# A change to a kernel

A Trainium2 kernel in raw Bass. Each change is traced through the code before it is run; then its result is given, and at the end why.

## The inputs

From the reference program:

~~~python
kernel_name = 'mk_macaron_d1_jaxref_r4_75b678'
_drawn_inputs = setup_inputs
def setup_inputs(seed: int=0):
    np.random.seed(seed)
    _w = jnp.asarray
    def _L0_attn_setup():
        import jax, jax.numpy as jnp
        import numpy as np
        D_MODEL = 256
        D_K = 256
        B = 4
        T = 512
        key = jax.random.key(seed)
        k_x, k_q, k_k, k_v = jax.random.split(key, 4)
        s = 1.0 / np.sqrt(D_MODEL)
        return {'x': jax.random.normal(k_x, (B, T, D_MODEL), dtype=jnp.float32), 'Wq': jax.random.normal(k_q, (D_MODEL, D_K), dtype=jnp.float32) * s, 'Wk': jax.random.normal(k_k, (D_MODEL, D_K), dtype=jnp.float32) * s, 'Wv': jax.random.normal(k_v, (D_MODEL, D_K), dtype=jnp.float32) * s}
    _L0_attn_in = _L0_attn_setup()
    def _L0_ffn_setup():
        import jax, jax.numpy as jnp
        import numpy as np
        BLOCK = 16
        _GRID = jnp.array([0.0, 0.5, 1.0, 1.5, 2.0, 3.0, 4.0, 6.0], dtype=jnp.float32)
        _MID = jnp.array([0.25, 0.75, 1.25, 1.75, 2.5, 3.5, 5.0], dtype=jnp.float32)
        def fp4_quant_dequant(x):
            shape = x.shape
            xb = x.reshape(shape[:-1] + (shape[-1] // BLOCK, BLOCK))
            scale = jnp.max(jnp.abs(xb), axis=-1, keepdims=True) / 6.0
            scale = jnp.maximum(scale, jnp.float32(1e-12))
            xn = xb / scale
            idx = jnp.searchsorted(_MID, jnp.abs(xn))
            q = _GRID[idx] * jnp.sign(xn) * scale
            return q.reshape(shape)
        def fp4_linear(x, w):
            xq = fp4_quant_dequant(x)
            wq = fp4_quant_dequant(w)
            return jnp.einsum('bsk,nk->bsn', xq, wq)
        key = jax.random.key(seed)
        k1, k2, k3, k4 = jax.random.split(key, 4)
        H, I = (256, 704)
        x = jax.random.normal(k1, (4, 1024, H), dtype=jnp.float32)
        w_gate = jax.random.normal(k2, (I, H), dtype=jnp.float32) * 0.02
        w_up = jax.random.normal(k3, (I, H), dtype=jnp.float32) * 0.02
        w_down = jax.random.normal(k4, (H, I), dtype=jnp.float32) * 0.02
        return {'x': x, 'w_gate': w_gate, 'w_up': w_up, 'w_down': w_down}
    _L0_ffn_in = _L0_ffn_setup()
    _d = {'L0_attn_x': _L0_attn_in['x'], 'L0_attn_Wq': _L0_attn_in['Wq'], 'L0_attn_Wk': _L0_attn_in['Wk'], 'L0_attn_Wv': _L0_attn_in['Wv'], 'L0_ffn_w_gate': _L0_ffn_in['w_gate'], 'L0_ffn_w_up': _L0_ffn_in['w_up'], 'L0_ffn_w_down': _L0_ffn_in['w_down']}
    _x0 = _d['L0_attn_x']
    _d['L0_attn_x'] = jax.random.normal(jax.random.fold_in(jax.random.key(seed), 1), (4, 2048, 256), dtype=_x0.dtype)
    del _x0
    return _d
def setup_inputs(seed=0):
    import zlib
    import numpy as np
    out = dict(_drawn_inputs(seed))
    spreads = {}
    factors = {}
    for name, (base, spread) in spreads.items():
        noise = np.random.default_rng([zlib.crc32(name.encode()), seed]).standard_normal(out[name].shape)
        drawn = base * np.exp(spread * noise) if base else spread * noise
        out[name] = jnp.asarray(drawn.astype(out[name].dtype))
    for name, factor in factors.items():
        out[name] = (out[name] * factor).astype(out[name].dtype)
    return out
~~~

## The kernel

This version passes the check below. Parts that the changes do not touch are left out, as marked.

~~~python
import concourse.bass as bass
from concourse import mybir
from contextlib import ExitStack
def macaron_block_kernel(nc, x_in, wq_in, wk_in, wv_in, wg_in, wu_in, wd_in, out):
    f32, f16, bf16, i32, i16 = (mybir.dt.float32, mybir.dt.float16, mybir.dt.bfloat16, mybir.dt.int32,
                                mybir.dt.int16)
    ALU, ACT, AX = mybir.AluOpType, mybir.ActivationFunctionType, mybir.AxisListType
    P = 128
    B, T, D = x_in.shape
    F = wg_in.shape[0]
    NT = B * T // P
    TB = T // P
    NP = NT // 2
    BL = 16
    XB, HB = D // BL, F // BL
    KT = D // P
    FT, FR = F // P, F % P
    RT = 2 * F // P
    GT = 4
# ... lines 20 to 22 left out
    SCALE_MIN = 1e-12
    SIXTH = 1.0 / 6.0
    Z_DOWN = D ** -0.5
    SPLIT9 = 2.0 ** 15 + 1.0
    CODE = 2.0 ** -14
# ... lines 28 to 31 left out
    X_UP, W_UP, Q_UP = 2.0 ** 10, 2.0 ** 13, 2.0 ** 3
# ... lines 33 to 35 left out
    Y_UP = 2.0 ** 6
    P_LN = 15.0 * 0.6931471805599453
    NEG = -3.0e38
    W_MIN, M_MIN = 2.0 ** -100, 2.0 ** -60
# ... lines 40 to 45 left out
    with ctx:
        def sb(name, shape, dt):
            return ctx.enter_context(nc.sbuf_tensor(name, shape, dt))
        def sem(name):
            return ctx.enter_context(nc.semaphore(name))
        x_sb = sb("x_sb", [P, NT * D], f32)
        wguT = sb("wguT", [P, 2, RT, KT, P], f16)
# ... lines 53 to 55 left out
        id16 = sb("id16", [P, P], f16)
        id32 = sb("id32", [P, P], f32)
        mask = sb("mask", [P, P], f32)
        cst = sb("cst", [P, 8], f32)
# ... lines 60 to 64 left out
        C_G, C_U, C_D, C_V, C_M = range(5)
# ... lines 66 to 68 left out
        def carve(cols, dt=f32):
            words = cols if dt in (f32, i32) else (cols + 1) // 2
            words += -words % 8
            v = arena[:, at[0]:at[0] + words]
            at[0] += words
            assert at[0] <= ARENA, at[0]
            return (v if dt == f32 else v.bitcast(dt))[:, 0:cols]
# ... lines 76 to 136 left out
        dn = carve(2 * F, i16)
        FW = F + FR
        dq16 = carve(2 * 2 * FW, f16).rearrange("p (l t f) -> p l t f", l=2, t=2)
        wq_raw, wk_raw, wv_raw = (carve(KT * D) for _ in range(3))
        wqT, wkT = (carve(KT * D) for _ in range(2))
        NB1, NB2 = RT * XB, 2 * HB
        wam, wsc, wri, wsp, wsd = (carve(NB1) for _ in range(5))
        wsh, wsl = (carve(NB1, f16) for _ in range(2))
        dam, dsc, dri, dsp, dsd = (carve(NB2) for _ in range(5))
        dsh, dsl = (carve(NB2, f16) for _ in range(2))
        am = carve(5)
        gam = carve(4)
        gpw = carve(4)
        gin = carve(4)
# ... lines 151 to 157 stand in the diff
        wy = carve(RT * D)
        ps = ctx.enter_context(nc.psum_tensor("ps", [P, 8, 512], f32))
        psf = ps.rearrange("p a c -> p (a c)")
        ps_gate, ps_up = ([psf[:, 1536 * u + F * k:1536 * u + F * (k + 1)] for u in range(2)] for k in range(2))
        GU_CUTS = (0, 512, 1024, 2 * F)
        ps_dn = [ps[:, 6 + u, 0:D] for u in range(2)]
        ps_m = ps[:, 7, :]
        ps_s = ps[:, 0:6, :].rearrange("p a c -> p (a c)")
        ps_o = ps[:, 6, 0:D]
        ps_a, ps_b = ps[:, 7, :], ps[:, 5, :]
# ... lines 168 to 175 stand in the diff
        w_tr, w_peak = sem("columns_transposed"), sem("column_maxima")
        d_qhi = sem("wd_q_hi")
        w_floor, w_pow, w_inv, w_cst = sem("w_floor"), sem("w_pow"), sem("w_inv"), sem("w_cst")
        w_s, w_rin, w_y, w_n, w_c, w_g, w_sp, w_sd, w_sh, w_sl, w_q = (
# ... lines 180 to 186 stand in the diff
        v_hi, m_floor = sem("wv_hi"), sem("m_floor")
        x_mean, x_sqs, x_ve, x_rstd, x_nr, x_z, x_amax, x_s, x_rin, x_sd, x_sh, x_sl, x_y, x_n, x_c, x_g, x_q = (
            sem("x_" + n) for n in ("mean", "squares", "var_eps", "rstd", "mean_rstd", "z", "amax", "scale", "rin", "sd",
                                    "shi", "slo", "y", "cells", "codes", "g", "q"))
        x_T = [sem(f"x_T{k}_landed") for k in range(2)]
        g_mm, u_mm = sem("gate_product"), sem("up_product")
# ... lines 193 to 196 left out
        h_T = [sem(f"h_T{k}_landed") for k in range(4)]
# ... lines 198 to 200 left out
        aux_mm, aux_hi, aux_lo = sem("aux_product"), sem("aux_hi"), sem("aux_lo")
        s_mm, s_mask, s_cmax, s_max, s_bias = (sem(n) for n in ("scores", "scores_masked", "chunk_max", "scores_max", "exp_bias"))
        p_exp, p_hi, p_lo = sem("exp_done"), sem("prob_hi"), sem("prob_lo")
        pT_hi, pT_lo = ({c: sem(f"prob_{n}_landed_{c}") for c in P_CAP} for n in ("hi", "lo"))
        z_T, pv = sem("z_T_landed"), sem("pv_product")
        o_rec, o_fac, o_add = sem("rowsum_inverse"), sem("out_factor"), sem("attention_added")
        keys_z, keys_v = sem("keys_z_copied"), sem("keys_v_copied")
# ... lines 208 to 224 stand in the diff
        X_SLOT = (7, 9, 11, 13)
        FIRST, END = LAG, TB + LAG
# ... lines 227 to 266 left out
        x_dram = x_in.rearrange("b (t p) d -> p (b t) d", p=P)
# ... lines 268 to 276 left out
        def sp_h_T(n, w):
# ... lines 278 to 280 left out
            nc.sync.dma_start_transpose(hT[w].rearrange("p (c r) -> p c r", r=P), hq[w % 2]).then_inc(h_T[w], 16)
        def sp_pair(gp, odd, first=False, x2=True, free=None):
            if not first:
                sp_h_T(gp * 2 - 1, (2 * odd - 1) % 4)
            if x2:
                sp_x_T(gp + 2, odd)
# ... lines 287 to 296 stand in the diff
                nc.sync.wait_ge(w_q, 2 * k + pl + 1)
                c0 = pl * RT * D
                nc.sync.dma_start_transpose(wguT[:, pl, t0:t1].rearrange("p t k c -> p (t k) c"),
                                            wq16[:, c0 + t0 * D:c0 + t1 * D]).then_inc(w_T[k], 16)
# ... lines 301 to 329 left out
        def sp_p_T(b, i, pl):
# ... lines 331 to 333 left out
                nc.sync.wait_ge(pv, before(b, i) + 1)
# ... lines 335 to 359 stand in the diff
                for pl, c0, c1, w in ((0, 0, FW, WD_HI), (1, 0, FW, WD_LO), (0, FR, F, WD_HI_SHIFTED)):
                    sp.dma_start_transpose(wdT[:, w:w + (c1 - c0) // P, t * P:(t + 1) * P], dq16[:, pl, t, c0:c1]
                                           ).then_inc(d_T, 16)
            sp_x_T(2, 0)
# ... lines 364 to 369 stand in the diff
                    sp_h_T(2 * k, 2 * k % 4)
# ... lines 371 to 461 left out
        def pool_pair(gp, odd, x3=True, x4=True, z1=False):
# ... lines 463 to 474 left out
        def _(pool):
# ... lines 476 to 486 left out
            for v in (id16[:], id32[:]):
                g.affine_select(out=v, in_=v, compare_op=ALU.not_equal, fill=1.0, base=0, pattern=[[-1, P]],
                                channel_multiplier=1)
# ... lines 490 to 495 stand in the diff
            pool_x_y(2)
# ... lines 497 to 524 left out
        def act_x_mean(q, p, par):
            if isinstance(q, int) and q >= 2:
                nc.scalar.wait_ge(x_nr, q - 1)
            for t in range(2):
                i = nc.scalar.activation(xjunk[t], x_sb[:, bass.ds((p * 2 + t) * D, D)], ACT.Copy, scale=-1.0 / D,
                                         accum_out=xnm[par][:, t:t + 1])
            i.then_inc(x_mean, 1)
        def act_x_squares(q, p, par):
# ... lines 533 to 537 left out
            for t in range(2):
                i = nc.scalar.activation(xjunk[2 + t], x_sb[:, bass.ds((p * 2 + t) * D, D)], ACT.Square,
                                         bias=xnm[par][:, t:t + 1], accum_out=xsq[par][:, t:t + 1])
            i.then_inc(x_sqs, 1)
        def act_x_z(q, p):
# ... lines 543 to 547 left out
            for t in range(2):
                i = nc.scalar.activation(xz[:, t * D:(t + 1) * D], x_sb[:, bass.ds((p * 2 + t) * D, D)], ACT.Identity,
                                         bias=col(xnr, t), scale=col(xr, t))
            i.then_inc(x_z, 1)
        def act_x_n(q):
            nc.scalar.wait_ge(x_y, q + 1)
            if not isinstance(q, int) or q >= 1:
                nc.scalar.wait_ge(x_c, q)
            nc.scalar.activation(xn, xy, ACT.Copy, scale=CELLS / (CODE * Z_DOWN), bias=-0.5).then_inc(x_n, 1)
        def act_silu(n, u):
            nc.scalar.wait_ge(g_mm, n + 1)
            if not isinstance(n, int) or n >= 2:
                nc.scalar.wait_ge(h_h, n - 1)
            nc.scalar.activation(sg[u], ps_gate[u], ACT.Silu,
                                 scale=cst[:, C_G:C_G + 1]).then_inc(h_silu, 1)
# ... lines 563 to 567 left out
        def act_h_c(n, u):
# ... lines 569 to 571 left out
            nc.scalar.activation(hc[u], hn[u], ACT.Copy, scale=0.25 * CODE, bias=0.125 * CODE).then_inc(h_c, 1)
        def act_h_fc(gp, odd):
# ... lines 574 to 576 left out
            nc.scalar.activation(hfc[odd], hpw, ACT.Identity, scale=cst[:, C_D:C_D + 1]).then_inc(h_fc, 1)
        def act_x_c(q):
# ... lines 579 to 586 stand in the diff
                act_h_n(a - 1, 1)
            if x4:
                act_x_mean(gp + 4, p + 4, odd)
# ... lines 590 to 616 left out
        def aux_src(u, bank=ps_a):
            return bank if u < KT else bank.rearrange("p (t d) -> p t d", d=D)
        def act_aux_hi(a, u, slot, par, bank=ps_a):
# ... lines 620 to 668 left out
        def _(act):
            def w_n_part(k):
                nt, r, _ = w_views(k)
                act.wait_ge(w_y, k + 1)
                nc.scalar.activation(wn[:, r].rearrange("p (t j b) -> p t j b", j=BL, b=XB),
                                     wy[:, r].rearrange("p (t b j) -> p t j b", j=BL, b=XB), ACT.Copy, scale=CELLS,
                                     bias=-0.5).then_inc(w_n, 1)
            def w_c_part(k):
                _, r, _ = w_views(k)
# ... lines 678 to 713 stand in the diff
                if first == ATTENTION:
                    act_attention(act)
                    continue
# ... lines 717 to 737 stand in the diff
                    if not first and k == NP - 3:
# ... lines 739 to 746 left out
        V = nc.vector
        def dve_x_amax(q):
            V.wait_ge(x_z, q + 1)
            V.tensor_reduce(xam.rearrange("p (t b) -> p t b", t=2), xz.rearrange("p (t b j) -> p t b j", t=2, j=BL),
                            axis=AX.X, op=ALU.max, apply_absolute_value=True).then_inc(x_amax, 1)
        def dve_x_s(q):
            V.wait_ge(x_amax, q + 1)
            V.tensor_scalar(xs, xam, X_S, SCALE_MIN / CODE, ALU.mult, ALU.max).then_inc(x_s, 1)
        def dve_x_rin(q):
            V.wait_ge(x_s, q + 1)
            V.reciprocal(xri, xs).then_inc(x_rin, 1)
        def dve_x_y(q):
            V.wait_ge(x_rin, q + 1)
            V.tensor_tensor(xy.rearrange("p (t j b) -> p t b j", t=2, j=BL),
                            xz.rearrange("p (t b j) -> p t b j", t=2, j=BL),
                            xri.rearrange("p (t b) -> p t b", t=2).unsqueeze(3).to_broadcast([P, 2, XB, BL]),
                            ALU.mult).then_inc(x_y, 1)
        def dve_x_sd(q):
            V.wait_ge(x_s, q + 1)
            V.scalar_tensor_tensor(xsd, xs, SPLIT9, xs, ALU.mult, ALU.subtract).then_inc(x_sd, 1)
        def dve_x_sh(q):
            V.wait_ge(x_sd, q + 1)
            V.scalar_tensor_tensor(xsh, xs, SPLIT9, xsd, ALU.mult, ALU.subtract).then_inc(x_sh, 1)
        def dve_x_sl(q):
            V.wait_ge(x_sh, q + 1)
            V.tensor_tensor(xsl, xs, xsh, ALU.subtract).then_inc(x_sl, 1)
        def dve_x_c(q):
            V.wait_ge(x_n, q + 1)
            V.tensor_scalar(xc, xn, 0.25 * CODE, 0.125 * CODE, ALU.mult, ALU.add).then_inc(x_c, 1)
        def dve_x_g(q):
            V.wait_ge(x_c, q + 1)
            V.tensor_scalar(xc.bitcast(i16), xc.bitcast(i16), ROUND_CODE, ROUND_CODE, ALU.add, ALU.subtract
                            ).then_inc(x_g, 1)
        def dve_x_q(q, pl, done=None):
# ... lines 781 to 791 left out
        def dve_h(n, u):
            V.wait_ge(u_mm, n + 1)
            V.wait_ge(h_silu, n + 1)
            if not isinstance(n, int) or n >= 2:
                V.wait_ge(h_y, n - 1)
            V.scalar_tensor_tensor(h[u], ps_up[u], cst[:, C_U:C_U + 1], sg[u], ALU.mult, ALU.mult).then_inc(h_h, 1)
# ... lines 798 to 801 left out
        def dve_h_s(n, u):
            V.wait_ge(h_amax, n + 1)
            V.tensor_scalar(hs[u], ham[u], SIXTH, SCALE_MIN, ALU.mult, ALU.max).then_inc(h_s, 1)
        def dve_h_rin(n, u):
            V.wait_ge(h_s, n + 1)
            V.reciprocal(hri[u], hs[u]).then_inc(h_rin, 1)
# ... lines 808 to 837 left out
        def dve_h_q(gp, u, landed):
# ... lines 839 to 842 left out
            V.tensor_tensor(hq[u].rearrange("p (l j b) -> p l j b", l=2, j=BL),
                            hc[u].rearrange("p (j b) -> p j b", j=BL).unsqueeze(1).to_broadcast([P, 2, BL, HB]),
                            hsp2.rearrange("p (l u b) -> p l u b", l=2, u=2)[:, :, u].unsqueeze(2
                            ).to_broadcast([P, 2, BL, HB]), ALU.mult).then_inc(h_q, 1)
        def dve_res(gp, odd, u, tile):
            V.wait_ge(d_mm, 2 * gp + u + 1)
            V.wait_ge(h_fc, gp + 1)
            xs_ = x_sb[:, bass.ds(tile * D, D)]
            V.scalar_tensor_tensor(xs_, ps_dn[u], hfc[odd][:, u:u + 1], xs_, ALU.mult, ALU.add).then_inc(res, 1)
        def dve_last_add(i):
# ... lines 853 to 859 stand in the diff
            if start is None:
                dve_res(gp - 2, odd, 0, p * 2 - 4)
# ... lines 862 to 923 left out
        def dve_aux_lo(a, u, slot, par, bank=ps_a):
# ... lines 925 to 987 left out
        def dve_attention(dve):
# ... lines 989 to 994 left out
            for s in range(FIRST, END - 2):
                dve_slot(B - 1, s, last=True)
# ... lines 997 to 1017 stand in the diff
                V.tensor_scalar(wn[:, r].bitcast(f16), wn[:, r], 0.25 * CODE, 0.125 * CODE, ALU.mult, ALU.add
                                ).then_inc(w_c, 1)
            def w_grid(k):
                _, r, _ = w_views(k)
                dve.wait_ge(w_c, k + 1)
                V.tensor_scalar(wn[:, r], wn[:, r], ROUND_CODE, ROUND_CODE, ALU.add, ALU.subtract).then_inc(w_g, 1)
            def w_q_part(k):
# ... lines 1025 to 1053 stand in the diff
            def d_planes(pl, sc, done):
                V.tensor_tensor(dq16[:, pl, :, 0:F].rearrange("p t (j b) -> p t j b", j=BL),
                                dn.bitcast(f16).rearrange("p (t j b) -> p t j b", t=2, j=BL),
                                sc.rearrange("p (t b) -> p t b", t=2).unsqueeze(2).to_broadcast([P, 2, BL, HB]),
# ... lines 1058 to 1165 stand in the diff
                dve.wait_ge(m_pow, 1)
                V.tensor_scalar(min_.bitcast(i32), mpw.bitcast(i32), -1, INV_BITS, ALU.mult, ALU.add).then_inc(m_inv, 1)
                V.tensor_scalar(cst[:, C_M:C_M + 1], mpw, 1.0 / (X_UP * Y_UP) / D ** 0.5, None, ALU.mult)
# ... lines 1169 to 1176 left out
            for first in PHASES:
# ... lines 1178 to 1180 left out
                if first:
                    for i in (TB - 2, TB - 1):
                        dve.wait_ge(pT_hi[color(i)], landed(B - 1, i))
                        dve.wait_ge(pT_lo[color(i)], landed(B - 1, i))
                if first:
                    dve_h(2 * first, 0)
                    dve_h_amax(2 * first, 0)
# ... lines 1188 to 1199 stand in the diff
                for k in range(NP - 6, NP):
# ... lines 1201 to 1213 left out
                for j in range(3, 0, -1):
                    dve_res(first + NP - (j + 1) // 2, j <= 2, j % 2, NT - j)
                    if not first:
                        for u in {3: (0, 1), 2: (2, 3)}.get(j, ()):
# ... lines 1218 to 1242 stand in the diff
                if c == 2:
                    i.then_inc(u_mm, 1)
        def pe_pair(gp, qd, par, start=None):
            for u in range(2):
                n, k = 2 * gp + u, None if start is None else 2 * start + u
                pe_gate_up(gp, qd, par, u, k)
                if k == 4:
                    if gp < NP:
                        nc.tensor.wait_ge(d_T, 96)
                        nc.tensor.wait_ge(m_floor, 1)
                    else:
                        nc.tensor.wait_ge(o_add, NT + 1)
# ... lines 1255 to 1261 stand in the diff
            steps = [(kt, xl, wl) for kt in range(KT) for xl, wl in ((0, 0), (0, 1), (1, 0))]
            for s, (kt, xl, wl) in enumerate(steps):
                i = nc.tensor.matmul(psf[:, 1536 * u + lo:1536 * u + hi], xv[:, u, xl, kt, :], wguT[:, wl, lo // P:hi // P, kt, :],
# ... lines 1265 to 1343 left out
        def pe_attention(pe):
# ... lines 1345 to 1349 left out
            for s in range(FIRST, END):
# ... lines 1351 to 1355 left out
                if s == END - 2:
                    pe_gate_up(NP + 1, NP // 2, 1, 1, 3)
# ... lines 1358 to 1366 stand in the diff
                nc.tensor.matmul(peak_all(r), ones[0:1, :], peak[r][0:1, 0:PEAKS[r][0]], start=True, stop=True
# ... lines 1368 to 1373 stand in the diff
                    for k in range(KT):
# ... lines 1375 to 1400 stand in the diff
                    pe_pair(i * 2 + (first + 4), i + (first // 2 + 2), 0)
# ... lines 1402 to 1409 left out
                if not first:
                    pe_aux(1, 1, NS - 1, ps_a0[1])
# ... lines 1412 to 1418 stand in the diff
_INS = ["L0_attn_x", "L0_attn_Wq", "L0_attn_Wk", "L0_attn_Wv", "L0_ffn_w_gate", "L0_ffn_w_up", "L0_ffn_w_down"]
# ... lines 1420 to 1434 left out
~~~

## The check

Each version is built for the chip and then run in the instruction-level simulator with its race detector on. The run must end, and the outputs must be finite and agree with the reference within bounds. A version can fail by a data race, a semaphore race, a deadlock, NaN or inf, wrong values, a read of memory that it has not written, or a refusal by the build. The simulator fills memory that was never written with NaN and refuses most reads of bytes that still belong to an earlier tile. The race detector takes semaphore waits and drains, with what follows from them, as order. Queue order serves between TensorE's matmuls and transposes, except in the row-tile case below; on another engine it does not order a compute instruction's write after an earlier compute instruction's read, whatever the distance. It also counts as data races, when nothing orders them, two engines on one PSUM bank and 32-partition quadrant, reads included; two matmuls from different row tiles of one tiling mode into one bank and quadrant; and two Pool instructions in which different Q7 cores both read or both write the same 16 partitions, the cores being counted from each operand's start partition. A wait on an engine's compute instruction covers its earlier compute instructions. Most reads of SBUF or PSUM bytes last written under another tensor's name are refused, padding included.

## Change 1, to the kernel above

~~~diff
--- before.py
+++ after.py
@@ -151,7 +151,7 @@
         gup = carve(4)
         mam, mgm, mpw, min_, mup = (carve(1) for _ in range(5))
         ones = carve(P)
-        peak = [carve(2) for _ in range(3)]
+        peak = [carve(2) for _ in range(4)]
         assert at[0] <= keys_end
         at[0] = keys_end
         w_raw = carve(RT * D)
@@ -168,8 +168,8 @@
         ps_a0 = [ps[:, k, :] for k in (1, 2, 4, 5)]
         ld_gate, ld_mid, ld_up, ld_down, ld_q, ld_k, ld_v = (
             sem(f"loaded_{n}") for n in ("gate", "gate_and_up", "up", "down", "q", "k", "v"))
-        X_PARTS = [(0, GT), (GT, TB)] + [(b * TB, (b + 1) * TB) for b in range(1, B)]
-        ld_x = [sem(f"loaded_x{k}") for k in range(len(X_PARTS))]
+        ld_gate_b = sem("loaded_gate_second_part")
+        ld_x = [sem(f"loaded_x{k}") for k in range(4)]
         consts_made = sem("consts_made")
         id_zeroed = sem("id_zeroed")
         w_amax, w_col, w_gmax = sem("w_amax"), sem("w_col"), sem("w_gmax")
@@ -180,7 +180,7 @@
             sem("w_" + n) for n in ("scale", "rin", "y", "cells", "codes", "g", "sp", "sd", "shi", "slo", "q"))
         d_amax, d_s, d_rin, d_y, d_n, d_c, d_g, d_sp, d_sd, d_sh, d_sl, d_q = (
             sem("wd_" + n) for n in ("amax", "scale", "rin", "y", "cells", "codes", "g", "sp", "sd", "shi", "slo", "q"))
-        w_T, d_T = [sem(f"w_T{k}_landed") for k in range(2)], sem("wd_T_landed")
+        w_T, d_T = [sem(f"w_T{k}_landed") for k in range(3)], sem("wd_T_landed")
         qk_tr, qk_ev, m_done, m_amax, m_pow, m_inv, m_up, m_hi, m_lo = (
             sem("m_" + n) for n in ("qk_transposed", "qk_evacuated", "product", "amax", "pow", "inv", "up",
                                     "hi", "lo"))
@@ -208,17 +208,17 @@
         stored = sem("stored")
         def blocks(v, tiles, n):
             return v.rearrange("p (t j b) -> p t b j", t=tiles, j=BL)
-        W_PIECES = ((0, FT), (FT, RT))
+        W_PIECES = ((0, 4), (4, 8), (8, RT))
         def w_views(k):
             t0, t1 = W_PIECES[k]
             a, b, c0, c1 = t0 * D, t1 * D, t0 * XB, t1 * XB
             return t1 - t0, slice(a, b), slice(c0, c1)
-        PEAKS = ((2, 4, 3), (2, 6, 2), (1, 6, 1))
-        def peak_row(r):
-            n, bank, columns = PEAKS[r]
-            return ps[0:1, bank, 0:columns * P]
+        PEAKS = ((1, 4, 2, slice(0, P + FR)), (1, 3, 2, slice(FR, 2 * P)), (2, 6, 2, slice(0, 2 * P)),
+                 (1, 6, 1, slice(0, P)))
+        def peak_row(r, columns):
+            return ps[0:1, PEAKS[r][1], columns]
         def peak_all(r):
-            n, bank, columns = PEAKS[r]
+            n, bank, columns, _ = PEAKS[r]
             return ps[:, bank, columns * P:columns * P + n]
         def col(v, c, rows=P):
             return v[0:rows, c:c + 1]
@@ -287,10 +287,9 @@
             if free is not None:
                 nc.sync.wait_ge(pv, free)
             sp_h_T(gp * 2, 2 * odd)
-        def sp_load_x(eng, k):
-            t0, t1 = X_PARTS[k]
-            eng.dma_start(x_sb[:, t0 * D:t1 * D].rearrange("p (t d) -> p t d", d=D),
-                          x_dram[:, t0:t1, :]).then_inc(ld_x[k], 16)
+        def load_x(eng, p):
+            eng.dma_start(x_sb[:, p * 2 * D:(p + 1) * 2 * D].rearrange("p (t d) -> p t d", d=D),
+                          x_dram[:, p * 2:(p + 1) * 2, :]).then_inc(ld_x[p if p < 2 else 2 + p % 2], 16)
         def sp_w_T(k):
             t0, t1 = W_PIECES[k]
             for pl in range(2):
@@ -335,25 +334,32 @@
             nc.sync.dma_start_transpose(pT[c][pl][:, 0:i + 1, :], pq[i % 2][pl][:, 0:w]).then_inc((pT_hi, pT_lo)[pl][c], 16)
         wr = w_raw.rearrange("p (t k) -> p t k", k=D)
         G1 = FT * P
-        def sp_load_gate(eng):
-            eng.dma_start(wr[:, 0:FT, :], wg_in[0:G1, :].rearrange("(t p) k -> p t k", p=P)).then_inc(ld_gate, 16)
-            eng.dma_start(wr[0:FR, FT, :], wg_in[G1:F, :]).then_inc(ld_mid, 16)
-        def act_load_up(eng):
-            eng.dma_start(wr[:, FT + 1:RT, :], wu_in[P - FR:F, :].rearrange("(t p) k -> p t k", p=P)).then_inc(ld_up, 16)
-            eng.dma_start(wr[FR:P, FT, :], wu_in[0:P - FR, :]).then_inc(ld_mid, 16)
+        def sp_load_gate(sp):
+            for t0, t1, ld in ((0, 3, ld_gate), (3, FT, ld_gate_b)):
+                sp.dma_start(wr[:, t0:t1, :], wg_in[t0 * P:t1 * P, :].rearrange("(t p) k -> p t k", p=P)).then_inc(ld, 16)
+            sp.dma_start(wr[0:FR, FT, :], wg_in[G1:F, :]).then_inc(ld_mid, 16)
+        def act_load_up(act):
+            act.dma_start(wr[FR:P, FT, :], wu_in[0:P - FR, :]).then_inc(ld_mid, 16)
+            act.dma_start(wr[:, FT + 1:RT, :], wu_in[P - FR:F, :].rearrange("(t p) k -> p t k", p=P)).then_inc(ld_up, 16)
         @block.sync
         def _(sp):
             sp_load_gate(sp)
-            sp_load_x(sp, 0)
+            for dst, src, ld in ((wq_raw, wq_in, ld_q), (wk_raw, wk_in, ld_k)):
+                sp.dma_start(dst.rearrange("p (t k) -> p t k", t=KT),
+                             src.rearrange("(t p) k -> p t k", p=P)).then_inc(ld, 16)
             sp.dma_start(d_raw.rearrange("p (t k) -> p t k", t=2),
                          wd_in.rearrange("(t p) k -> p t k", p=P)).then_inc(ld_down, 16)
-            for dst, src, ld in ((wq_raw, wq_in, ld_q), (wk_raw, wk_in, ld_k), (wv_raw, wv_in, ld_v)):
-                sp.dma_start(dst.rearrange("p (t k) -> p t k", t=KT),
-                             src.rearrange("(t p) k -> p t k", p=P)).then_inc(ld, 16)
+            sp.dma_start(wv_raw.rearrange("p (t k) -> p t k", t=KT),
+                         wv_in.rearrange("(t p) k -> p t k", p=P)).then_inc(ld_v, 16)
+            load_x(sp, 2)
+            load_x(sp, 3)
             sp_w_T(0)
             sp_x_T(0, 0)
             sp_w_T(1)
+            sp_w_T(2)
             sp_x_T(1, 1)
+            load_x(sp, 4)
+            load_x(sp, 5)
             sp.wait_ge(d_qhi, 2)
             sp.wait_ge(d_q, 2)
             for t in range(2):
@@ -364,6 +370,8 @@
             for k in range(NP):
                 if k < NP - 2:
                     sp_pair(k, k % 2, first=(k == 0), x2=(k > 0))
+                    if k + 6 < NP:
+                        load_x(sp, k + 6)
                 else:
                     sp_h_T(2 * k - 1, (2 * k - 1) % 4)
                     sp_z_T(k - (NP - 2))
@@ -490,6 +498,7 @@
             g.affine_select(out=mask[:], in_=mask[:], compare_op=ALU.is_ge, fill=NEG, base=0, pattern=[[-1, P]],
                             channel_multiplier=1).then_inc(consts_made, 1)
             pool_x_rstd(0, 0)
+            pool_x_y(0)
             pool_x_rstd(1, 1)
             pool_x_y(1)
             pool_x_rstd(2, 0)
@@ -579,8 +588,10 @@
             nc.scalar.wait_ge(x_n, q + 1)
             nc.scalar.wait_ge(x_q, q)
             nc.scalar.activation(xc, xn, ACT.Copy, scale=0.25 * CODE, bias=0.125 * CODE).then_inc(x_c, 1)
-        def act_pair(gp, p, odd, start=None, x2=True, x3=True, x4=True, z1=False):
+        def act_pair(gp, p, odd, start=None, x2=True, x3=True, x4=True, z1=False, loaded=None):
             a = 2 * gp
+            if loaded is not None:
+                nc.scalar.wait_ge(ld_x[2 + odd], loaded)
             if not (isinstance(gp, int) and gp == 0):
                 act_silu(a, 0)
             if start != 0:
@@ -678,36 +689,44 @@
                 act.wait_ge(w_n, k + 1)
                 nc.scalar.activation(wn[:, r].bitcast(f16), wn[:, r], ACT.Copy, scale=0.25 * CODE, bias=0.125 * CODE
                                      ).then_inc(w_c, 1)
+            load_x(act, 0)
             act_load_up(act)
+            load_x(act, 1)
             act.wait_ge(consts_made, 1)
             act_load_table(ACT.Silu)
             act.wait_ge(ld_x[0], 16)
             act_x_mean(0, 0, 0)
             act_x_squares(0, 0, 0)
-            sp_load_x(act, 1)
             act_x_z(0, 0)
             w_n_part(0)
-            sp_load_x(act, 2)
-            w_n_part(1)
+            act.wait_ge(ld_x[1], 16)
+            act_x_mean(1, 1, 1)
+            act_x_squares(1, 1, 1)
             act_x_n(0)
+            act_x_c(0)
             for e, dst in enumerate((wqT, wkT)):
                 act.wait_ge(qk_tr, e + 1)
                 nc.scalar.activation(dst, ps[:, 5 + e, :], ACT.Copy).then_inc(qk_ev, 1)
+            act_x_z(1, 1)
+            w_n_part(1)
             act.wait_ge(w_c, 1)
             w_c_part(1)
-            act_x_mean(1, 1, 1)
-            act_x_squares(1, 1, 1)
-            act_x_z(1, 1)
-            act.wait_ge(ld_x[1], 16)
+            w_n_part(2)
+            w_c_part(2)
+            act_x_n(1)
+            act.wait_ge(ld_x[2], 16)
             act_x_mean(2, 2, 0)
+            act_x_c(1)
             act_x_squares(2, 2, 0)
-            act_x_n(1)
             act_x_z(2, 2)
+            act_silu(0, 0)
             act.wait_ge(d_y, 1)
             nc.scalar.activation(dn.rearrange("p (t j b) -> p t j b", t=2, j=BL),
                                  dy.rearrange("p (t b j) -> p t j b", t=2, j=BL), ACT.Copy, scale=CELLS, bias=-0.5
                                  ).then_inc(d_n, 1)
-            act_silu(0, 0)
+            act.wait_ge(d_n, 1)
+            nc.scalar.activation(dn.bitcast(f16), dn, ACT.Copy, scale=0.25 * CODE, bias=0.125 * CODE).then_inc(d_c, 1)
+            act.wait_ge(ld_x[3], 16)
             act_x_mean(3, 3, 1)
             act_x_squares(3, 3, 1)
             for first in PHASES:
@@ -717,21 +736,11 @@
                 if first:
                     act_load_table(ACT.Silu)
                     act.wait_ge(p_lo, NT)
-                act_pair(first, 0, 0, start=0)
-                act_pair(first + 1, 1, 1, start=1)
-                if first:
-                    with act.Fori(0, (NP - 6) // 2) as i:
-                        act_pair(i * 2 + (first + 2), i * 2 + 2, 0)
-                        act_pair(i * 2 + (first + 3), i * 2 + 3, 1)
-                else:
-                    for part in range(2, len(X_PARTS)):
-                        p0, p1 = 2 if part == 2 else TB // 2 * (part - 1) - 4, TB // 2 * part - 4
-                        if part + 1 < len(X_PARTS):
-                            sp_load_x(act, part + 1)
-                        act.wait_ge(ld_x[part], 16)
-                        with act.Fori(0, (p1 - p0) // 2) as i:
-                            act_pair(i * 2 + p0, i * 2 + p0, 0)
-                            act_pair(i * 2 + (p0 + 1), i * 2 + (p0 + 1), 1)
+                act_pair(first, 0, 0, start=0, loaded=None if first else 32)
+                act_pair(first + 1, 1, 1, start=1, loaded=None if first else 32)
+                with act.Fori(0, (NP - 6) // 2) as i:
+                    act_pair(i * 2 + (first + 2), i * 2 + 2, 0, loaded=None if first else i * 16 + 48)
+                    act_pair(i * 2 + (first + 3), i * 2 + 3, 1, loaded=None if first else i * 16 + 48)
                 for k in range(NP - 4, NP):
                     act_pair(first + k, k, k % 2, x2=(k < NP - 2), x3=(k < NP - 3), x4=(k < NP - 4),
                              z1=(not first and k == NP - 1))
@@ -853,7 +862,8 @@
             dve_attention_add((B - 1) * TB + i, i, ((B - 1) * TB + i) * D)
         def dve_pair(gp, qd, p, odd, start=None, x2=True, x3=True, end=False, adds=False):
             a = 2 * gp
-            dve_h_rin(a, 0)
+            if start != 0 or gp != 0:
+                dve_h_rin(a, 0)
             if x2:
                 dve_x_sh(gp + 2)
             dve_h(a + 1, 1)
@@ -997,21 +1007,43 @@
         @block.vector
         def _(dve):
             dve.wait_ge(id_zeroed, 1)
-            def w_amax_part(k):
-                _, r, c = w_views(k)
-                V.tensor_reduce(wam[:, c], w_raw[:, r].rearrange("p (b j) -> p b j", j=BL), axis=AX.X, op=ALU.max,
-                                apply_absolute_value=True).then_inc(w_amax, 1)
+            def w_amax_part(t0, t1):
+                V.tensor_reduce(wam[:, t0 * XB:t1 * XB], w_raw[:, t0 * D:t1 * D].rearrange("p (b j) -> p b j", j=BL),
+                                axis=AX.X, op=ALU.max, apply_absolute_value=True).then_inc(w_amax, 1)
+            PARTS = (slice(0, W_PIECES[0][1] * XB), slice(W_PIECES[0][1] * XB, NB1))
+            SCALED = (slice(0, (FT + 1) * XB), slice((FT + 1) * XB, NB1))
+            def w_scale(n):
+                c = SCALED[n]
+                dve.wait_ge(w_amax, (2, 3)[n])
+                V.tensor_scalar(wsc[:, c], wam[:, c], SIXTH, SCALE_MIN, ALU.mult, ALU.max).then_inc(w_s, 1)
+            def w_rinv(n):
+                c = SCALED[n]
+                dve.wait_ge(w_s, n + 1)
+                V.reciprocal(wri[:, c], wsc[:, c]).then_inc(w_rin, 1)
+            def w_diff(n):
+                c = PARTS[n]
+                dve.wait_ge(w_sp, (1, 5)[n])
+                V.scalar_tensor_tensor(wsd[:, c], wsp[:, c], SPLIT9, wsp[:, c], ALU.mult, ALU.subtract).then_inc(w_sd, 1)
+            def w_hi(n):
+                c = PARTS[n]
+                dve.wait_ge(w_sd, n + 1)
+                V.scalar_tensor_tensor(wsh[:, c], wsp[:, c], SPLIT9, wsd[:, c], ALU.mult, ALU.subtract).then_inc(w_sh, 1)
+            def w_lo(n):
+                c = PARTS[n]
+                dve.wait_ge(w_sh, n + 1)
+                V.tensor_tensor(wsl[:, c], wsp[:, c], wsh[:, c], ALU.subtract).then_inc(w_sl, 1)
             def w_y_part(k):
                 _, r, c = w_views(k)
                 nb = c.stop - c.start
+                dve.wait_ge(w_rin, 1 if k == 0 else 2)
                 V.tensor_tensor(wy[:, r].rearrange("p (b j) -> p b j", j=BL),
                                 w_raw[:, r].rearrange("p (b j) -> p b j", j=BL),
                                 wri[:, c].unsqueeze(2).to_broadcast([P, nb, BL]), ALU.mult).then_inc(w_y, 1)
             def find_peaks(r):
-                n = PEAKS[r][0]
-                dve.wait_ge(w_tr, (3, 5, 6)[r])
-                V.tensor_reduce(peak[r][0:1, 0:n], peak_row(r).rearrange("p (n c) -> p n c", n=n), axis=AX.X, op=ALU.max
-                                ).then_inc(w_peak, 1)
+                n, _, _, columns = PEAKS[r]
+                dve.wait_ge(w_tr, (2, 4, 6, 7)[r])
+                V.tensor_reduce(peak[r][0:1, 0:n], peak_row(r, columns).rearrange("p (n c) -> p n c", n=n), axis=AX.X,
+                                op=ALU.max).then_inc(w_peak, 1)
             def w_code(k):
                 _, r, _ = w_views(k)
                 dve.wait_ge(w_n, k + 1)
@@ -1025,29 +1057,37 @@
                 nt, r, c = w_views(k)
                 dve.wait_ge(w_g, k + 1)
                 for pl, sc, done in ((0, wsh, w_sh), (1, wsl, w_sl)):
-                    dve.wait_ge(done, 1)
+                    dve.wait_ge(done, 1 if k == 0 else 2)
                     c0 = pl * RT * D
                     V.tensor_tensor(
                         wq16[:, c0 + r.start:c0 + r.stop].rearrange("p (t j b) -> p t j b", j=BL, b=XB),
                         wn[:, r].bitcast(f16).rearrange("p (t j b) -> p t j b", j=BL, b=XB),
                         sc[:, c].rearrange("p (t b) -> p t b", b=XB).unsqueeze(2).to_broadcast([P, nt, BL, XB]),
                         ALU.mult).then_inc(w_q, 1)
-            def w_norm(m):
-                c = slice(2 * m, 2 * m + 2)
+            def norm_columns(m):
+                return (slice(0, 1), slice(1, 2), slice(2, 4))[m]
+            def norm_floor(m):
                 dve.wait_ge(w_gmax, m + 1)
-                V.tensor_scalar(gam[:, c], peak_all(m), W_MIN, None, ALU.max).then_inc(w_floor, 1)
+                V.tensor_scalar(gam[:, norm_columns(m)], peak_all(m), W_MIN, None, ALU.max).then_inc(w_floor, 1)
+            def norm_pow(m):
+                c = norm_columns(m)
                 dve.wait_ge(w_floor, m + 1)
                 V.tensor_scalar(gpw[:, c].bitcast(i32), gam[:, c].bitcast(i32), EXP_BITS, None, ALU.bitwise_and
                                 ).then_inc(w_pow, 1)
+            def norm_inv(m):
+                c = norm_columns(m)
                 dve.wait_ge(w_pow, m + 1)
                 V.tensor_scalar(gin[:, c].bitcast(i32), gpw[:, c].bitcast(i32), -1, INV_BITS, ALU.mult, ALU.add
                                 ).then_inc(w_inv, 1)
-                for k, f in (((C_G, 1.0 / Q_UP), (C_U, 1.0 / Q_UP)), ((C_D, 0.5 / Q_UP), (C_V, 1.0 / Y_UP)))[m]:
-                    V.tensor_scalar(cst[:, k:k + 1], gpw[:, k:k + 1], f, None, ALU.mult)
+            def norm_factors(m):
+                c = norm_columns(m)
                 dve.wait_ge(w_inv, m + 1)
-                for k in (2 * m, 2 * m + 1):
+                for k in range(c.start, c.stop):
                     i = V.tensor_scalar(gup[:, k:k + 1], gin[:, k:k + 1], W_UP if k == 3 else Q_UP / CODE, None, ALU.mult)
                 i.then_inc(w_cst, 1)
+                for k, f in (((C_G, 1.0 / Q_UP),), ((C_U, 1.0 / Q_UP),), ((C_D, 0.5 / Q_UP), (C_V, 1.0 / Y_UP)))[m]:
+                    V.tensor_scalar(cst[:, k:k + 1], gpw[:, k:k + 1], f, None, ALU.mult)
+            def normed(m):
                 dve.wait_ge(w_cst, m + 1)
             def column_peak(k, v):
                 V.tensor_reduce(am[:, k:k + 1], v, axis=AX.X, op=ALU.max, apply_absolute_value=True).then_inc(w_col, 1)
@@ -1058,108 +1098,126 @@
                                 ALU.mult).then_inc(done, 1)
                 dve.wait_ge(done, 1)
                 V.tensor_copy(dq16[:, pl, :, F:FW], dq16[:, pl, :, 0:FR]).then_inc(done, 1)
+            def m_scale():
+                dve.wait_ge(w_gmax, 4)
+                V.tensor_scalar(mgm, peak_all(3), M_MIN, None, ALU.max).then_inc(m_floor, 1)
             gt = FT * XB
+            a_end = W_PIECES[0][1] * XB
             dve.wait_ge(ld_gate, 16)
-            w_amax_part(0)
-            dve.wait_ge(w_amax, 1)
+            w_amax_part(0, 3)
+            dve.wait_ge(ld_gate_b, 16)
+            dve.wait_ge(ld_mid, 32)
+            w_amax_part(3, FT + 1)
+            dve.wait_ge(w_amax, 2)
+            w_scale(0)
             column_peak(0, wam[:, 0:gt])
-            dve.wait_ge(ld_mid, 32)
-            dve.wait_ge(ld_up, 16)
-            w_amax_part(1)
-            dve.wait_ge(w_amax, 2)
             column_peak(1, wam[:, gt:gt + XB])
-            column_peak(2, wam[:, gt + XB:NB1])
-            V.tensor_scalar(wsc, wam, SIXTH, SCALE_MIN, ALU.mult, ALU.max).then_inc(w_s, 1)
-            dve.wait_ge(w_s, 1)
-            V.reciprocal(wri, wsc).then_inc(w_rin, 1)
-            dve.wait_ge(w_rin, 1)
+            w_rinv(0)
             w_y_part(0)
+            dve_x_amax(0)
             find_peaks(0)
-            dve_x_amax(0)
             dve_x_s(0)
             dve_x_rin(0)
-            w_y_part(1)
-            w_norm(0)
-            dve_x_y(0)
-            for n, (r, c, k) in enumerate(((slice(0, P), slice(0, gt), 0), (slice(0, FR), slice(gt, gt + XB), 0),
-                                           (slice(FR, P), slice(gt, gt + XB), 1), (slice(0, P), slice(gt + XB, NB1), 1))):
-                V.tensor_scalar(wsp[r, c], wsc[r, c], gup[r, k:k + 1], None, ALU.mult).then_inc(w_sp, 1)
-            dve.wait_ge(w_sp, 4)
-            V.scalar_tensor_tensor(wsd, wsp, SPLIT9, wsp, ALU.mult, ALU.subtract).then_inc(w_sd, 1)
+            dve.wait_ge(ld_up, 16)
+            w_amax_part(FT + 1, RT)
+            norm_floor(0)
+            dve.wait_ge(w_amax, 3)
+            column_peak(2, wam[:, gt + XB:NB1])
+            norm_pow(0)
+            w_scale(1)
+            norm_inv(0)
             w_code(0)
-            dve.wait_ge(w_sd, 1)
-            V.scalar_tensor_tensor(wsh, wsp, SPLIT9, wsd, ALU.mult, ALU.subtract).then_inc(w_sh, 1)
+            norm_factors(0)
+            normed(0)
+            V.tensor_scalar(wsp[:, 0:a_end], wsc[:, 0:a_end], gup[:, 0:1], None, ALU.mult).then_inc(w_sp, 1)
+            dve_x_sd(0)
+            w_diff(0)
             w_grid(0)
-            dve.wait_ge(w_sh, 1)
-            V.tensor_tensor(wsl, wsp, wsh, ALU.subtract).then_inc(w_sl, 1)
-            dve_x_sd(0)
+            w_hi(0)
+            dve_x_sh(0)
+            w_lo(0)
+            dve_x_sl(0)
             w_q_part(0)
-            dve_x_sh(0)
-            dve_x_c(0)
-            dve_x_sl(0)
             dve_x_g(0)
+            w_rinv(1)
             dve_x_q(0, 0)
             dve_x_q(0, 1)
+            find_peaks(1)
+            w_y_part(1)
+            norm_floor(1)
+            w_y_part(2)
+            norm_pow(1)
+            dve_x_amax(1)
+            norm_inv(1)
+            dve_x_s(1)
+            norm_factors(1)
+            dve_x_rin(1)
+            normed(1)
+            for r, c, k in ((slice(0, P), slice(a_end, gt), 0), (slice(0, FR), slice(gt, gt + XB), 0),
+                            (slice(FR, P), slice(gt, gt + XB), 1), (slice(0, P), slice(gt + XB, NB1), 1)):
+                V.tensor_scalar(wsp[r, c], wsc[r, c], gup[r, k:k + 1], None, ALU.mult).then_inc(w_sp, 1)
             w_grid(1)
+            w_diff(1)
+            dve_x_sd(1)
+            w_hi(1)
+            dve_x_sh(1)
+            w_lo(1)
+            dve_x_sl(1)
             w_q_part(1)
-            dve_x_amax(1)
-            dve_x_s(1)
+            w_grid(2)
+            w_q_part(2)
             dve.wait_ge(ld_v, 16)
             column_peak(4, wv_raw)
-            dve_x_rin(1)
+            dve_x_g(1)
+            dve_x_q(1, 0, (0, 0))
+            dve_x_q(1, 1)
             dve.wait_ge(ld_down, 16)
             V.tensor_reduce(dam, d_raw.rearrange("p (b j) -> p b j", j=BL), axis=AX.X, op=ALU.max,
                             apply_absolute_value=True).then_inc(d_amax, 1)
+            dve.wait_ge(m_done, 1)
+            V.tensor_reduce(mam, ps_m, axis=AX.X, op=ALU.max, apply_absolute_value=True).then_inc(m_amax, 1)
             dve.wait_ge(d_amax, 1)
+            V.tensor_scalar(dsc, dam, SIXTH, SCALE_MIN, ALU.mult, ALU.max).then_inc(d_s, 1)
             column_peak(3, dam)
-            V.tensor_scalar(dsc, dam, SIXTH, SCALE_MIN, ALU.mult, ALU.max).then_inc(d_s, 1)
             dve.wait_ge(d_s, 1)
             V.reciprocal(dri, dsc).then_inc(d_rin, 1)
-            dve_x_sd(1)
+            dve_x_amax(2)
+            dve_x_s(2)
             dve.wait_ge(d_rin, 1)
             V.tensor_tensor(dy.rearrange("p (b j) -> p b j", j=BL), d_raw.rearrange("p (b j) -> p b j", j=BL),
                             dri.unsqueeze(2).to_broadcast([P, NB2, BL]), ALU.mult).then_inc(d_y, 1)
-            dve_x_sh(1)
-            dve_x_c(1)
-            dve_x_sl(1)
-            dve_x_g(1)
-            dve_x_q(1, 0, (0, 0))
-            dve_x_q(1, 1)
-            find_peaks(1)
-            dve_x_amax(2)
-            dve_x_s(2)
             dve_x_rin(2)
+            find_peaks(2)
+            dve_h(0, 0)
+            norm_floor(2)
             dve_x_sd(2)
-            dve_h(0, 0)
+            norm_pow(2)
             dve_h_amax(0, 0)
-            w_norm(1)
+            norm_inv(2)
+            dve_h_s(0, 0)
+            norm_factors(2)
+            dve_h_rin(0, 0)
+            normed(2)
             V.tensor_scalar(dsp, dsc, gup[:, 2:3], None, ALU.mult).then_inc(d_sp, 1)
-            dve.wait_ge(d_n, 1)
-            V.tensor_scalar(dn.bitcast(f16), dn, 0.25 * CODE, 0.125 * CODE, ALU.mult, ALU.add).then_inc(d_c, 1)
             dve.wait_ge(d_sp, 1)
             V.scalar_tensor_tensor(dsd, dsp, SPLIT9, dsp, ALU.mult, ALU.subtract).then_inc(d_sd, 1)
+            dve.wait_ge(d_sd, 1)
+            V.scalar_tensor_tensor(dsh, dsp, SPLIT9, dsd, ALU.mult, ALU.subtract).then_inc(d_sh, 1)
             dve.wait_ge(d_c, 1)
             V.tensor_scalar(dn, dn, ROUND_CODE, ROUND_CODE, ALU.add, ALU.subtract).then_inc(d_g, 1)
-            dve.wait_ge(d_sd, 1)
-            V.scalar_tensor_tensor(dsh, dsp, SPLIT9, dsd, ALU.mult, ALU.subtract).then_inc(d_sh, 1)
-            dve_h_s(0, 0)
             dve.wait_ge(d_sh, 1)
             V.tensor_tensor(dsl, dsp, dsh, ALU.subtract).then_inc(d_sl, 1)
+            find_peaks(3)
             dve.wait_ge(d_g, 1)
             d_planes(0, dsh, d_qhi)
             dve.wait_ge(d_sl, 1)
             d_planes(1, dsl, d_q)
-            dve.wait_ge(m_done, 1)
-            V.tensor_reduce(mam, ps_m, axis=AX.X, op=ALU.max, apply_absolute_value=True).then_inc(m_amax, 1)
             def wv_planes():
                 wv_hi, wv_lo = (wv_sb[:, :, l, :] for l in range(2))
                 wvr = wv_raw.rearrange("p (t k) -> p t k", t=KT)
                 V.tensor_scalar(wv_hi, wvr, gup[:, 3:4], None, ALU.mult).then_inc(v_hi, 1)
                 dve.wait_ge(v_hi, 1)
                 V.scalar_tensor_tensor(wv_lo, wvr, gup[:, 3:4], wv_hi, ALU.mult, ALU.subtract).then_inc(v_hi, 1)
-            def m_scale():
-                dve.wait_ge(w_gmax, 3)
-                V.tensor_scalar(mgm, peak_all(2), M_MIN, None, ALU.max).then_inc(m_floor, 1)
             def m_planes():
                 dve.wait_ge(m_floor, 1)
                 V.tensor_scalar(mpw.bitcast(i32), mgm.bitcast(i32), EXP_BITS, None, ALU.bitwise_and).then_inc(m_pow, 1)
@@ -1188,12 +1246,11 @@
                     dve_h_s(2 * first, 0)
                 dve_pair(first, first // 2, 0, 0, start=0)
                 if not first:
-                    find_peaks(2)
-                    wv_planes()
                     m_scale()
+                    m_planes()
                 dve_pair(first + 1, first // 2, 1, 1, start=1, adds=(first > 0))
                 if not first:
-                    m_planes()
+                    wv_planes()
                 with dve.Fori(0, (NP - 8) // 4) as i:
                     for j in range(4):
                         dve_pair(i * 4 + (first + 2 + j), i * 2 + (first // 2 + 1 + j // 2), i * 4 + (2 + j), j % 2)
@@ -1218,25 +1275,27 @@
                             dve_aux_lo(u, u, NS - 1, 0, ps_a0[u])
                         if j == 2:
                             dve_z_stats(2, 2 * GT * D)
-        def pe_down(n, qd, w):
+        def pe_idle_products(bank, count):
+            for _ in range(count):
+                nc.tensor.matmul(bank, id16[:], wguT[:, 0, 0, :, :].rearrange("p k c -> p (k c)"), start=True, stop=True)
+        def pe_down(n, qd, w, fill=0):
             qd, w = quad(qd, w)
-            nc.tensor.wait_ge(h_T[w], qd * 16 + 16)
             if not isinstance(n, int) or n >= 2:
                 nc.tensor.wait_ge(res, n - 1)
+            pe_idle_products(ps_dn[w % 2], fill)
+            nc.tensor.wait_ge(h_T[w], qd * 16 + 16)
             for s, (c, k) in enumerate(DOWN_STEPS):
                 i = nc.tensor.matmul(ps_dn[w % 2], hT[w][:, c * P:(c + 1) * P], wdT[:, k, :], start=(s == 0),
                                      stop=(s == len(DOWN_STEPS) - 1))
             i.then_inc(d_mm, 1)
-        def pe_gate_up(gp, qd, par, u, k, between=None):
+        def pe_gate_up(gp, qd, par, u, k):
             if u == 0:
                 nc.tensor.wait_ge(x_T[par], qd * 16 + 16)
             if k is None or k >= 2:
                 nc.tensor.wait_ge(h_h, 2 * gp + u - 1)
             for c in range(len(GU_CUTS) - 1):
-                if k == 0 and c == 1:
-                    if between is not None:
-                        between()
-                    nc.tensor.wait_ge(w_T[1], 32)
+                if k == 0 and c >= 1:
+                    nc.tensor.wait_ge(w_T[c], 32)
                 i = gate_up(par, u, c)
                 if c == 1:
                     i.then_inc(g_mm, 1)
@@ -1255,7 +1314,7 @@
                 if k == 5 and gp < NP:
                     nc.tensor.wait_ge(m_lo, 1)
                 if k is None or k >= 4:
-                    pe_down(n - 4, qd, 2 * par + u - 4)
+                    pe_down(n - 4, qd, 2 * par + u - 4, fill=0)
         def gate_up(par, u, c):
             lo, hi = GU_CUTS[c:c + 2]
             xv = xT[par].rearrange("p (t l k c) -> p t l k c", t=2, l=2, k=KT)
@@ -1358,9 +1417,9 @@
         @block.tensor
         def _(pe):
             def column_peaks(r):
-                for n, (k, ready) in enumerate((((0, 1), (1, 2), (2, 3)), ((3, 5), (4, 5)), ((None, 1),))[r]):
-                    pe.wait_ge(w_col if r < 2 else m_amax, ready)
-                    nc.tensor.transpose(peak_row(r)[:, n * P:(n + 1) * P], mam if r == 2 else am[:, k:k + 1], id32[:]
+                for n, (k, ready) in enumerate((((0, 1), (1, 2)), ((1, 2), (2, 3)), ((3, 5), (4, 5)), ((None, 1),))[r]):
+                    pe.wait_ge(m_amax if r == 3 else w_col, ready)
+                    nc.tensor.transpose(peak_row(r, slice(n * P, (n + 1) * P)), mam if r == 3 else am[:, k:k + 1], id32[:]
                                         ).then_inc(w_tr, 1)
             def peaks_to_all(r):
                 pe.wait_ge(w_peak, r + 1)
@@ -1368,6 +1427,8 @@
                                  ).then_inc(w_gmax, 1)
             pe.wait_ge(consts_made, 1)
             column_peaks(0)
+            peaks_to_all(0)
+            column_peaks(1)
             for e, (src, ld) in enumerate(((wq_raw, ld_q), (wk_raw, ld_k))):
                 pe.wait_ge(ld, 16)
                 for it in range(KT):
@@ -1375,26 +1436,28 @@
                         i = nc.tensor.transpose(ps[:, 5 + e, k * D + it * P:k * D + (it + 1) * P],
                                                 src[:, it * D + k * P:it * D + (k + 1) * P], id32[:])
                 i.then_inc(qk_tr, 1)
-            peaks_to_all(0)
             pe.wait_ge(qk_ev, 2)
             for it in range(KT):
                 for k in range(KT):
                     i = nc.tensor.matmul(ps_m[:, it * D:(it + 1) * D], wqT[:, k * D + it * P:k * D + (it + 1) * P],
                                          wkT[:, k * D:(k + 1) * D], start=(k == 0), stop=(k == KT - 1))
             i.then_inc(m_done, 1)
+            peaks_to_all(1)
             pe.wait_ge(w_T[0], 32)
             for first in PHASES:
                 if first == ATTENTION:
                     pe_attention(pe)
                     continue
                 if not first:
-                    pe_gate_up(0, 0, 0, 0, 0, between=lambda: column_peaks(1))
-                    peaks_to_all(1)
+                    pe_gate_up(0, 0, 0, 0, 0)
+                    column_peaks(2)
+                    peaks_to_all(2)
                     pe_gate_up(0, 0, 0, 1, 1)
-                    column_peaks(2)
+                    pe.wait_ge(w_floor, 3)
+                    column_peaks(3)
                     pe_gate_up(1, 0, 1, 0, 2)
+                    peaks_to_all(3)
                     pe_gate_up(1, 0, 1, 1, 3)
-                    peaks_to_all(2)
                 for k in range(2, 4):
                     pe_pair(first + k, (first + k) // 2, k % 2, start=k)
                 with pe.Fori(0, (NP - 8) // 2) as i:
@@ -1412,7 +1475,7 @@
                     pe.wait_ge(h_h, NT)
                     pe_aux(2, 2, NS - 1, ps_a0[2])
                 pe_down(n - 3, n // 4 - 1, 1)
-                pe_down(n - 2, n // 4 - 1, 2)
+                pe_down(n - 2, n // 4 - 1, 2, fill=0 if first else 28)
                 if not first:
                     pe_aux(3, 3, NS - 1, ps_a0[3])
                 pe_down(n - 1, n // 4 - 1, 3)
~~~

### Trace

1. The diff, hunk by hunk.
- `peak` gets a fourth `carve(2)`, which is 8 more words after rounding.
- `ld_x` becomes four semaphores, `ld_gate_b` is new, and `w_T` has three entries.
- `W_PIECES` becomes (0,4), (4,8), (8,11). `PEAKS` gets four rows, on banks 4, 3, 6 and 6.
- `load_x(eng, p)` moves one pair. It increments `ld_x[p]` for p below 2, else `ld_x[2 + p % 2]`.
- SP gets gate loads in two parts, new load order, `sp_w_T(2)`, `load_x` of 2, 3, 4, 5, and `load_x(sp, k + 6)` in its loop.
- Pool gains `pool_x_y(0)`.
- ACT takes `x_c` for pairs 0 and 1, `w_n`/`w_c` piece 2 and `d_c`; `act_pair` takes `loaded`.
- `dve_pair` skips `dve_h_rin` at gp 0, and the DVE prologue is rewritten. `m_planes` now precedes pair 1 and `wv_planes` follows it.
- PE has four peak groups, a per-cut `w_T[c]` wait, `pe_idle_products`, and fill 28 in one tail `pe_down`.

2. Pieces and cuts. RT = 1408/128 = 11, FT = 5, FR = 64. `GU_CUTS` of 0, 512, 1024, 1408 are tiles 0-4, 4-8, 8-11, equal to the pieces. `wait_ge(w_T[c], 32)` counts both planes' transposes of piece c, and cut 0 is held by `pe.wait_ge(w_T[0], 32)`. `sp_w_T(k)` waits for `w_q` at 2k+pl+1, reaching 6, and `w_q_part` runs three times with two increments. The counts agree.

3. Weight scales. `w_amax_part(3, FT + 1)` reads tiles 3, 4, 5 after `ld_gate_b` 16 and `ld_mid` 32, so both halves of tile 5 are present. `w_scale(0)` covers six tiles at `w_amax` 2; piece 0 needs four. Piece 1 needs tiles 4 to 7 and waits for `w_rin` 2. `w_sp` gets 1, then four more, and `w_diff(1)` waits for 5. Piece 0 reads `gup[:, 0:1]`, gate only, which is right for tiles 0 to 3.

4. Peak groups. Group 0 transposes `am` columns 0 and 1 into bank 4 and reduces 0:192, which is five gate tiles plus rows 0-63 of the mixed tile. Group 1 puts columns 1 and 2 in bank 3 and reduces 64:256, the up side. Group 2 needs `w_col` 5, and `column_peak(4)` and `column_peak(3)` are the fourth and fifth. The `w_tr` thresholds 2, 4, 6, 7 match.

5. Do banks collide? `norm_floor(0)` reads bank 4 while PE writes banks 3, 5, 6, 7. Gate/up with u=1 writes banks 3 to 5, but only after `peaks_to_all(2)`, which waits for `w_peak` 3. That DVE instruction follows `norm_floor(0)` and `norm_floor(1)`. Bank 6 is rewritten by `column_peaks(3)` only after `pe.wait_ge(w_floor, 3)`. Its last DVE read is `m_floor`, awaited at k == 4 before `pe_down`. Bank 7 is held by `m_lo` at k == 5. No collision appears.

6. Could the prologue deadlock? `norm_floor(1)` needs PE past `qk_ev` 2; ACT gets there after `act_x_n(0)`, which needs Pool's `x_y(0)`, which needs `x_rin(0)`, issued earlier by DVE. `dve_x_amax(1)` needs `x_z` 2, behind the same evacuation. `w_grid(1)` needs `w_c` 2, then `w_y` 2, issued before. `dve_h(0, 0)` needs `u_mm` 1 and `h_silu` 1; both depend on pieces and `x_T` produced earlier. `find_peaks(3)` needs column 7, which PE issues after `norm_floor(2)`, earlier on DVE. There is no cycle in the printed lines. Pool's body for `x_y` is left out.

7. Constants. `norm_factors` writes `cst` after the `w_cst` increment. Are those writes seen? `act_silu(0, 0)` waits for `g_mm`, which follows `w_T` and later `w_q` increments on DVE; a wait on an engine's compute instruction covers its earlier compute instructions. C_U is covered likewise through `u_mm`. C_D is written before the pair-0 `h_s` of tile 1, on which `hfc` must depend.

8. Idle products. With fill 28, PE writes bank 6 after `wait_ge(res, n - 1)` for tile n-2, so the residual of tile n-4 has left bank 6. The operands are f16 [128,128] and f16 [128,256], both long written, and the real group restarts with `start=True`. This is harmless.

9. Streaming loads in steady state. The pair with index g waits for load g+4: 32 for g = 0 and 1, i*16+48 after, so i = 0 covers loads 2, 4, 6 on `ld_x[2]`. With NP = 32 the last Fori trip, i = 12, has g = 26 and 27, loads 30 and 31, thresholds 240. `ld_x[2]` then holds 15 loads, 240. `load_x(sp, k + 6)` follows `sp_h_T(2k)`, whose data passes through ACT work of pair k, after its wait for load k+4. So in the loop the previous DMA of that semaphore has been awaited before the next is issued.

10. The same question for the first reuse. Load 4 reuses `ld_x[2]` after load 2. SP issues it after `sp_x_T(1, 1)`, which needs pair 1's `x_q`, hence `x_c(1)`. ACT issues `act_x_c(1)` after `act.wait_ge(ld_x[2], 16)`. Load 4 is therefore behind that wait.

11. Load 5 reuses `ld_x[3]` after load 3. SP issues it directly behind load 4, with the same predecessors. ACT's `act.wait_ge(ld_x[3], 16)` stands after `act_x_c(1)`, squares 2, `act_x_z(2, 2)`, `act_silu(0, 0)` and the two `dn` activations. Does any earlier wait see load 3? No printed instruction before `load_x(sp, 5)` waits on `ld_x[3]`. So, if no other wait orders them, loads 3 and 5 may be in flight together, with 16 increments each, when ACT waits for 16.

12. Does the SP queue order them? The Trainium skill's DMA page says completion is not FIFO per issuing engine, and that two DMAs in flight sharing one semaphore let a threshold pass on the later one's engine completions. If they are, the wait of 16 can be met by increments of load 5 before pair 3 of x has landed. `act_x_mean(3, 3, 1)` then reads it. The large time gap on a given schedule does not create an order.

13. Weighing. Numbers, banks and thresholds agree elsewhere. `peak` growth of 8 words meets an assert whose slack is not printed. The fault that likely stands is the `ld_x[3]` wait for 16, if loads 3 and 5 are both able to meet it. Values on the simulated schedule would probably be right, so the detector's report is what is expected: a semaphore race. The remaining doubt is whether it treats two DMAs of one queue as ordered.

Verdict before the run: it fails with a semaphore race (chance of passing: 30 in 100).

### Result

The version passed the check. It also gave the right result on a Trainium2 chip.

## Why change 1 passed

A near version failed with a data race:

~~~text
PsumBankConflict: PSUM bank conflict (core 0): DVE READ(ps) and the earlier PE WRITE(ps) both use PSUM bank 6, partitions 0-31, and nothing orders them: the earlier instruction is PE instruction #58 and engine DVE is only synchronized with PE instructions through #39.
Prior Instruction I-7180 :  PE Matmult wait:S[m_amax]>=1 out=[dt.float32@ps_set+3072:[[4096, 1], [1, 128]]] in=[dt.float32@id32_set:[[128, 128], [1, 128]], dt.float32@arena_set+17272:[[30336, 128], [1, 1]]] start_tensor_calc=True stop_tensor_calc=True is_transpose=True tile_size=(128, 32) tile_position=(0, 0)  update:S[columns_transposed]++1
[cut]
~~~

From that version to this one:

~~~diff
--- before.py
+++ after.py
@@ -1099,4 +1099,7 @@
                 dve.wait_ge(done, 1)
                 V.tensor_copy(dq16[:, pl, :, F:FW], dq16[:, pl, :, 0:FR]).then_inc(done, 1)
+            def m_scale():
+                dve.wait_ge(w_gmax, 4)
+                V.tensor_scalar(mgm, peak_all(3), M_MIN, None, ALU.max).then_inc(m_floor, 1)
             gt = FT * XB
             a_end = W_PIECES[0][1] * XB
@@ -1205,9 +1208,9 @@
             dve.wait_ge(d_sh, 1)
             V.tensor_tensor(dsl, dsp, dsh, ALU.subtract).then_inc(d_sl, 1)
+            find_peaks(3)
             dve.wait_ge(d_g, 1)
             d_planes(0, dsh, d_qhi)
             dve.wait_ge(d_sl, 1)
             d_planes(1, dsl, d_q)
-            find_peaks(3)
             def wv_planes():
                 wv_hi, wv_lo = (wv_sb[:, :, l, :] for l in range(2))
@@ -1216,7 +1219,4 @@
                 dve.wait_ge(v_hi, 1)
                 V.scalar_tensor_tensor(wv_lo, wvr, gup[:, 3:4], wv_hi, ALU.mult, ALU.subtract).then_inc(v_hi, 1)
-            def m_scale():
-                dve.wait_ge(w_gmax, 4)
-                V.tensor_scalar(mgm, peak_all(3), M_MIN, None, ALU.max).then_inc(m_floor, 1)
             def m_planes():
                 dve.wait_ge(m_floor, 1)
@@ -1454,9 +1454,9 @@
                     peaks_to_all(2)
                     pe_gate_up(0, 0, 0, 1, 1)
+                    pe.wait_ge(w_floor, 3)
                     column_peaks(3)
                     pe_gate_up(1, 0, 1, 0, 2)
                     peaks_to_all(3)
                     pe_gate_up(1, 0, 1, 1, 3)
-                    pe_idle_products(ps_dn[0], 24)
                 for k in range(2, 4):
                     pe_pair(first + k, (first + k) // 2, k % 2, start=k)
~~~

The place most easily broken is PSUM bank 6, which peak groups 2 and 3 share: `PEAKS` gives both bank 6, and group 2's broadcast sits in columns 256 to 257 of it. DVE reads that broadcast in `norm_floor(2)`. PE next writes the bank in `column_peaks(3)`. The line `pe.wait_ge(w_floor, 3)` makes PE wait until that read has completed.

The near version lacks it (hunk 4). Counting PE matmuls and transposes from one gives 18 through `peaks_to_all(1)`, 36 after the first `pe_gate_up`, 38 after `column_peaks(2)`, 39 for `peaks_to_all(2)`, 57 after the second `pe_gate_up`, and 58 for the `mam` transpose. This matches the message: the write is #58, and DVE is synchronized through #39, the `w_gmax` increment that `norm_floor(2)` waits for. The DVE read is not named in the message, but this count picks `norm_floor(2)`. Disjoint columns do not help: the message and the PSUM page both go by bank and quadrant.

Hunk 4 also drops `pe_idle_products(ps_dn[0], 24)`, further bank 6 writes after `peaks_to_all(3)`. Whether they would conflict with `m_scale`'s read was not run separately.

The trace in hindsight. The forecast was wrong. Steps 11 and 12 made the shared `ld_x[3]` the verdict: they took it that load 3 and load 5 could both meet `act.wait_ge(ld_x[3], 16)`. The printed lines show no wait on `ld_x[3]` before `load_x(sp, 5)`, and the DMA page does warn of one semaphore shared by two loads in flight. What was assumed is that nothing orders load 5 after load 3. Both DMAs are issued by SP, and the run reports nothing. The passing version has this layout. The chip run gave the right result, but one run does not prove an order; load 3 is issued before all the gate and up weight transposes and load 5 after them. An early pass of the wait was not seen in either run.

Step 5 closed the real risk with the right line. Step 7's claim that `hfc` "must depend" on tile 1's `h_s` was asserted without a printed line. The counts in steps 2, 3, 4 and 9 recount correctly.

To carry over. When a new small product reuses a PSUM bank whose earlier broadcast another engine still reads, look for a wait on that read's own increment, or on a later compute instruction of the same engine, before the write. Keep a page's shared-semaphore warning for DMAs apart from a forecast that the checker will report it: first look for waits that order the second DMA after the first.
